# A change to a kernel

A Trainium2 kernel in Tile. Each change is traced through the code before it is run; then its result is given, and at the end why.

## The inputs

From the reference program:

~~~python
kernel_name = 'mk_decoder_postln_d1_seqx_r4_3c0ffb'
~~~

The reference program's inputs, by name, type and shape:

~~~text
x: float32 [16, 512, 256]
ctx_512: float32 [16, 64, 128]
L0_attn_pre_norm_w: float32 [256]
L0_attn_in_proj_w: float32 [768, 256]
L0_attn_short_w: float32 [768, 1, 3]
L0_attn_short_b: float32 [768]
L0_attn_log_poles: float32 [256, 16, 1]
L0_attn_residues: float32 [256, 16]
L0_attn_D_skip: float32 [256]
L0_attn_out_proj_w: float32 [256, 256]
L0_attn_post_norm_w: float32 [256]
L0_attn_l1_w: float32 [672, 256]
L0_attn_l2_w: float32 [672, 256]
L0_attn_l3_w: float32 [256, 672]
L0_xattn_Wk: float32 [256, 256]
L0_xattn_bk: float32 [256]
L0_xattn_Wq: float32 [256, 256]
L0_xattn_bq: float32 [256]
L0_xattn_Wv: float32 [256, 256]
L0_xattn_bv: float32 [256]
L0_xattn_Wck: float32 [128, 256]
L0_xattn_bck: float32 [256]
L0_xattn_Wcq: float32 [256, 256]
L0_xattn_bcq: float32 [256]
L0_xattn_Wcv: float32 [128, 256]
L0_xattn_bcv: float32 [256]
L0_xattn_Wp: float32 [256, 256]
L0_xattn_bp: float32 [256]
L0_ffn_U1: float32 [256, 64]
L0_ffn_V1: float32 [64, 1024]
L0_ffn_b1: float32 [1024]
L0_ffn_U2: float32 [1024, 64]
L0_ffn_V2: float32 [64, 256]
L0_ffn_b2: float32 [256]
~~~

## The kernel

This version passes the check below. Parts that the changes do not touch are left out, as marked.

~~~python
from contextlib import ExitStack
import concourse.bass as bass
import concourse.tile as tile
from concourse import mybir
from concourse._compat import with_exitstack
from concourse.masks import make_identity
F32 = mybir.dt.float32
I32 = mybir.dt.int32
AF = mybir.ActivationFunctionType
ALU = mybir.AluOpType
AX = mybir.AxisListType
PSUM = bass.MemoryType.PSUM
DRAM = bass.MemoryType.DRAM
P = 128
NEG = -1.0e30
HEADS = 16
HD = 16
SLOT = 32
VS = 17
VA = HEADS * VS + SLOT - VS + 1
class Buf:
    def __init__(self, cls):
        self.cls, self.seen, self.left, self.slot, self.t = cls, [], 0, None, None
# ... lines 24 to 35 left out
        self.n, self.engines, self.cost, self.lat, self.prio, self.fn = n, engines, cost, lat, prio, fn
        self.deps, self.users, self.bufs = set(), [], []
        self.ready, self.start, self.end, self.engine = 0.0, None, None, None
class Plan:
# ... lines 40 to 42 left out
        self.tiles, self.ops = tiles, []
    def op(self, engines, cost, fn, prio, r=(), w=(), lat=0.0, after=()):
        o = Op(len(self.ops), engines.split(), cost, lat, prio, fn)
        self.ops.append(o)
        o.deps.update(after)
        for items, writes in ((r, False), (w, True)):
            for item in items:
                b, part = item if isinstance(item, tuple) else (item, None)
                for p2, o2, w2 in b.seen:
                    if (writes or w2) and o2 is not o and (part is None or p2 is None or part == p2):
                        o.deps.add(o2)
                b.seen.append((part, o, writes))
                if b not in o.bufs:
                    o.bufs.append(b)
        return o
    def schedule(self):
# ... lines 59 to 68 left out
        events, left, done = [0.0], len(self.ops), []
# ... lines 70 to 82 left out
        while left:
# ... lines 84 to 87 left out
            for e in self.ENGINES:
                if until[e] > now:
                    continue
                kept, chosen = [], None
# ... lines 92 to 127 left out
        return sorted(done, key=lambda o: (o.start, o.n))
    def emit(self):
        for o in self.schedule():
            for b in o.bufs:
                b.t = self.tiles[b.cls][b.slot[1]]
            o.fn(o.engine)
@with_exitstack
def decoder_layer(
    ctx: ExitStack,
    tc: tile.TileContext,
    x: bass.AP,
    cross: bass.AP,
    pre_w: bass.AP,
    in_wT: bass.AP,
    conv_w: bass.AP,
    conv_b: bass.AP,
    poles: bass.AP,
    resid: bass.AP,
    skip: bass.AP,
    out_wT: bass.AP,
    post_w: bass.AP,
    l1T: bass.AP,
    l2T: bass.AP,
    l3T: bass.AP,
    wq: bass.AP,
    bq: bass.AP,
    wk: bass.AP,
    bk: bass.AP,
    wv: bass.AP,
    bv: bass.AP,
    wcq: bass.AP,
    bcq: bass.AP,
    wck: bass.AP,
    bck: bass.AP,
    wcv: bass.AP,
    bcv: bass.AP,
    wp: bass.AP,
    bp: bass.AP,
    u1: bass.AP,
    v1: bass.AP,
    b1: bass.AP,
    u2: bass.AP,
    v2: bass.AP,
    b2: bass.AP,
    out: bass.AP,
):
    nc = tc.nc
    B, T, D = x.shape
    TC, CC = cross.shape[1:]
    KD = D // P
    NT = T // P
# ... lines 179 to 191 stand in the diff
    make_identity(nc, ident)
    mask_qk = const.tile([P, P], F32, name="mask_qk")
    nc.gpsimd.memset(mask_qk, 0.0)
    nc.gpsimd.affine_select(
        out=mask_qk, in_=mask_qk, compare_op=ALU.is_ge, fill=NEG, base=0,
        pattern=[[-1, P]], channel_multiplier=1,
    )
    mhalf = const.tile([P, NT], F32, name="mhalf")
    nc.gpsimd.memset(mhalf, -0.5)
    hpad = dram.tile([D + 1, P], F32, name="hpad")
    yconv = dram.tile([NT, B, D, P], F32, name="yconv")
    gates = dram.tile([B, P, KD * T], F32, name="gates")
    weights = ctx.enter_context(tc.tile_pool(name="weights", bufs=1))
    def tiles(home, name, n, shape):
        return [home.tile(shape, F32, name=f"{name}{k}") for k in range(n)]
    def pe(n):
        return 0.037 + 0.00167 * n
    def tiled(n):
        return 0.17 + 0.00167 * n
    def dve(n):
        return 0.16 + n / 960.0
    def act(n, bias=False):
        return 0.18 + n / 1200.0 + (0.12 if bias else 0.0)
    def pool_(n):
        return 0.2 + n / 470.0
    TR = 0.58
    def copy(e, dst, src):
        if e == "DVE":
            nc.vector.tensor_copy(dst, src)
        else:
            nc.scalar.copy(dst, src)
    def rsqrt_op(small, col, scl, eps, prio):
        def fn(e):
            st = small.t
            nc.gpsimd.tensor_scalar(st[:, :, 8:9], st[:, :, col : col + 1], scl, eps, ALU.mult, ALU.add)
            nc.gpsimd.tensor_tensor(st[:, :, 8:9], st[:, :, 8:9], mhalf.unsqueeze(2), ALU.pow)
        plan.op("POOL", 1.4, fn, prio, r=[small], w=[(small, "r")])
    def rms_ops(x, prio):
        sq, junk = Buf("small"), Buf("junk")
        for c in range(NT):
            plan.op(
# ... lines 233 to 236 left out
                prio, r=[(x, c)], w=[(sq, c), junk],
            )
        rsqrt_op(sq, 0, 1.0 / D, 1e-6, prio)
        return sq
    def scale_ops(x, sq, prio, on="DVE"):
# ... lines 242 to 248 left out
    def transposed(src, view, prio, dst=None):
        dst = dst or Buf("xT")
        for k in range(KD):
            ps = Buf("mm")
            def tr(e, k=k, ps=ps):
                for c in range(NT):
                    nc.tensor.transpose(ps.t[:, bass.ts(c, P)], view(src.t)[:, c, bass.ts(k, P)], ident)
            plan.op("PE", TR, tr, prio, r=[src], w=[ps])
            plan.op(
                "ACT DVE", (act(T), dve(T)), lambda e, k=k, ps=ps: copy(e, dst.t[:, k, :], ps.t), prio,
                r=[ps], w=[(dst, k)],
            )
        return dst
    R8 = 8
    NR = D // HPG
    with ExitStack() as front:
# ... lines 265 to 267 left out
            "mm": tiles(fps, "fmm", 8, [P, T]),
            "x": tiles(fp_, "fx", 11, [P, R8 * P]),
            "row": tiles(fp_, "frow", 9, [P, T]),
            "state": tiles(fp_, "state", 2, [P, R8, HPG * B]),
            "small": tiles(fp_, "fsmall", 4, [P, NT, 10]),
# ... lines 273 to 277 left out
        plan = Plan(pool)
# ... lines 279 to 308 left out
        XV, HPAD, NEAR, INW, CW, LP, W = (Buf("none") for _ in range(7))
        pool["none"] = [None] * 7
        marks = []
        def at_seq(b):
            return marks[b : b + 1] if b >= 0 else ()
        def load_in(dst, src, prio, w, after=()):
            plan.op("SP", 0.4, lambda e: nc.sync.dma_start(out=dst, in_=src), prio, w=w, lat=4.0, after=after)
        def project(b):
# ... lines 317 to 339 left out
            xT = transposed(x_, lambda t: t, pr - 120, View("x", lambda t: t.rearrange("p (k n) -> p k n", k=KD)))
# ... lines 341 to 344 left out
                def mm(e, m=m, ps=ps):
                    for k in range(KD):
                        nc.tensor.matmul(
                            ps.t, inw[:, k, bass.ts(m, P)], xT.t[:, k, :], start=(k == 0), stop=(k == KD - 1)
                        )
# ... lines 350 to 395 left out
        for k, (dst, src) in enumerate(((lp, poles), (rs, resid))):
# ... lines 397 to 407 left out
        ps = Buf("mm")
        def turn_poles(e, ps=ps):
            for n, src in enumerate((lp, rs)):
                for c in range(HPG):
                    cols = ident.rearrange("p (q c r) -> p q c r", c=HPG, r=R8)[:, :, c, :]
# ... lines 413 to 420 left out
                "DVE", 0.25, lambda e, n=n, t=t, ps=ps: nc.vector.tensor_copy(t, ps.t[:, bass.ts(n, NR)]), 170,
                r=[ps], w=[(LP, f"T{n}")],
            )
        for k in range(KD):
            h = Buf("h")
            for n in range(NS):
# ... lines 427 to 434 left out
                def add(e, k=k, n=n, ee=ee, h=h):
# ... lines 436 to 448 left out
        plan.op(
            "SP", 0.4, lambda e: nc.sync.dma_start(out=hpad[D : D + 1, :], in_=zero_row), 160, w=[(HPAD, KD)],
            lat=3.0,
# ... lines 452 to 461 left out
        for blk in range(NR // R8):
# ... lines 463 to 465 left out
            for c in range(HPG):
                toe = View("x", lambda t: t.rearrange("p (d u) -> p d u", u=P))
                def load_toe(e, toe=toe, at=d0 + c * R8):
                    hp = hpad[at : at + R8, :]
                    src = bass.AP(hp.tensor, hp.offset, [[1, P], [1, R8 * P]])
                    nc.sync.dma_start(out=toe.t.rearrange("p d u -> p (d u)"), in_=src)
                early = blk * HPG + c < 5
                plan.op(
                    "SP", 0.4, load_toe, pc - 50, r=[HPAD], w=[toe], lat=4.0,
                    after=at_seq(4 + c if early else B - 1),
# ... lines 476 to 531 left out
            for c in range(HPG):
# ... lines 533 to 540 left out
                plan.op("PE", 1.0, toe_mm, pc + 10, r=[XV, toes[c]], w=[ys[c]])
            for par in range(2):
                def far_mm(e, par=par, ys=ys, st=st, far=far):
                    for rp in range(R8 // 2):
                        r = par * R8 // 2 + rp
                        for c in range(HPG):
                            part = slice(c * SLOT, c * SLOT + NS)
                            nc.tensor.matmul(
                                ys[c].t[bass.ts(par, 64), bass.ts(rp, P)], st.t[part, r, :], far.t[part, r, :],
                                start=False, stop=True, skip_group_check=True,
                            )
                plan.op("PE", 0.65, far_mm, pc + 10, r=[st, far], w=ys)
            for c in range(HPG):
                o = View("row", lambda t: t.rearrange("p (q u) -> p q u", u=P))
                plan.op(
                    "ACT DVE", (act(T), dve(T)),
# ... lines 557 to 561 left out
                for par in range(2):
                    plan.op(
                        "ACT", 0.1,
                        lambda e, c=c, o=o, par=par, d0=d0: nc.scalar.dma_start(
                            out=yconv.rearrange("j b d t -> (j b) d t")[
                                :, d0 + c * R8 + par * R8 // 2 : d0 + c * R8 + (par + 1) * R8 // 2, :
                            ],
                            in_=o.t[bass.ts(par, 64)],
                        ),
                        pc + 10, r=[o], lat=3.0,
                    )
        parts_ = [0]
        def fetch(dst, src):
            parts_[0] += 1
            n = parts_[0]
            load_in(dst, src, 450, [(W, n)], at_seq(min(2 + n // 4, B - 2)))
        def load(src, shape, name):
            t = weights.tile(shape, F32, name=name)
            fetch(t, src)
# ... lines 581 to 610 stand in the diff
            nc.gpsimd.memset(t, 0.0)
            for src, at in parts:
                for r in range(HPG):
                    rows_at = r * SLOT + at
# ... lines 615 to 628 stand in the diff
                plan.op(
                    "POOL", 2.0,
                    lambda e, k=k, wt=wt: nc.gpsimd.tensor_scalar(
                        wt[:, k, :], wt[:, k, :], postw[:, k : k + 1], None, ALU.mult
                    ),
                    900, r=[W],
                )
        u1_s = weights.tile([P, KD, 2, RANK], F32, name="u1_s")
        v1_s = weights.tile([P, NH // 2 * P], F32, name="v1_s")
        v2_s = weights.tile([P, D], F32, name="v2_s")
        v1_halves = v1.rearrange("r (p s n) -> s r p n", s=2, n=P)
        for n in range(2):
            half = bass.ts(n, RANK)
            fetch(u1_s[:, :, n, :], u1.rearrange("(k p) f -> p k f", p=P))
            fetch(v1_s[half, :].rearrange("r (p n) -> r p n", n=P), v1_halves[n])
            fetch(v2_s[half, :], v2)
        u1_s = u1_s.rearrange("p k s f -> p k (s f)")
        u2_s = rows(u2, "u2_s")
        b1_s = load(b1, [P, NH], "b1_s")
        b2_s = load(b2.to_broadcast([P, D]), [P, D], "b2_s")
        self_row = weights.tile([P, 1], F32, name="self_row")
        cross_row = weights.tile([P, 1], F32, name="cross_row")
        even = weights.tile([P, 1], F32, name="even")
        odd = weights.tile([P, 1], F32, name="odd")
        for t, col in ((self_row, ident[:, HD::SLOT]), (cross_row, ident[:, 0::SLOT])):
            nc.vector.tensor_reduce(t, col, AX.X, ALU.add)
        for t, r0 in ((even, 0), (odd, 1)):
            cols = ident.rearrange("p (a r s) -> p a r s", r=2, s=SLOT)[:, :, r0, :]
            nc.vector.tensor_reduce(t, cols, AX.XY, ALU.add)
        bck_even = weights.tile([P, G], F32, name="bck_even")
        bck_odd = weights.tile([P, G], F32, name="bck_odd")
        bias_p = load(bp.to_broadcast([P, D]), [P, D], "bias_p")
        bvt = weights.tile([P, 2, KD], F32, name="bvt")
        for n, src in enumerate((bv, bcv)):
# ... lines 663 to 669 stand in the diff
            nc.vector.tensor_tensor(bvt[:, 0, :], bvt[:, 0, :], bvt[:, 1, :], ALU.add)
        plan.op("DVE", 0.5, biases, 900, r=[W], w=[(W, "b")])
        bvb, ps = Buf("row"), Buf("mm")
        plan.op(
            "DVE", 0.4,
            lambda e: nc.vector.tensor_copy(
                bvb.t[:, 0 : KD * P].rearrange("p (k n) -> p k n", k=KD),
                bvt[:, 0, :].unsqueeze(2).to_broadcast([P, KD, P]),
            ),
            900, r=[W], w=[bvb],
        )
        def bias_mm(e):
            for k in range(KD):
                nc.tensor.matmul(
                    ps.t[:, 0:D], bvb.t[:, bass.ts(k, P)], wp_s[:, k, :], start=(k == 0), stop=(k == KD - 1)
                )
        plan.op("PE", 0.9, bias_mm, 900, r=[W, bvb], w=[ps])
        plan.op(
            "DVE", 0.4, lambda e: nc.vector.tensor_tensor(bias_p, ps.t[:, 0:D], bias_p, ALU.add), 900, r=[ps, W]
        )
        ctxT = weights.tile([CC, B * TC], F32, name="ctxT")
        cflat = cross.rearrange("b k c -> (b k) c")
        for n in range(B * TC // P):
            ct, ps_ = Buf("row"), Buf("mm")
            plan.op(
                "SP", 0.4, lambda e, n=n, ct=ct: nc.sync.dma_start(out=ct.t[:, 0:CC], in_=cflat[bass.ts(n, P), :]),
                900, w=[ct], lat=3.0, after=at_seq(4 + n),
            )
            plan.op(
                "PE", 0.15, lambda e, ct=ct, ps_=ps_: nc.tensor.transpose(ps_.t[:, 0:CC], ct.t[:, 0:CC], ident),
                900, r=[ct], w=[ps_],
            )
            plan.op(
                "ACT DVE", (0.3, 0.3), lambda e, n=n, ps_=ps_: copy(e, ctxT[:, bass.ts(n, P)], ps_.t[:, 0:CC]), 900,
                r=[ps_],
            )
        with tc.manual_schedule():
            plan.emit()
    kept = ctx.enter_context(tc.tile_pool(name="kept", bufs=1, reuse_waits="tile"))
    psum = ctx.enter_context(tc.tile_pool(name="ps", bufs=1, space=PSUM, reuse_waits="tile"))
    scale = 1.0 / float(HD) ** 0.5
    pool = {
        "scores": tiles(psum, "scores", 1, [P, HPG, T]),
        "av": tiles(psum, "av", 1, [P, T]),
        "mm": tiles(psum, "mm", 3, [P, T]),
        "xt": tiles(kept, "xt", 4, [P, NT, D]),
        "yt": tiles(kept, "yt", 2, [P, KD, T]),
# ... lines 717 to 725 stand in the diff
        "va": tiles(kept, "va", 2, [P, NT, VA]),
        "vc": tiles(kept, "vc", 2, [P, HEADS // 2, 2, SLOT]),
# ... lines 728 to 735 stand in the diff
    for t in pool["va"]:
        nc.gpsimd.memset(t, 0.0)
        nc.gpsimd.memset(t[:, :, 0 : HEADS * VS : VS], 1.0)
    for t in pool["vc"]:
# ... lines 740 to 745 stand in the diff
    gelus = [[] for _ in range(B + 3)]
    exps = [[] for _ in range(B + 3)]
    gelus_pe = [[] for _ in range(B + 3)]
    exps_pe = [[] for _ in range(B + 3)]
    def layernorm_ops(x, prio):
        small = Buf("small")
        for c in range(NT):
            def stats(e, c=c):
                nc.vector.bn_stats(small.t[:, c, 0:6], x.t[:, c, :])
                nc.vector.bn_aggr(small.t[:, c, 6:8], small.t[:, c, 0:6])
            plan.op("DVE", 0.6, stats, prio, r=[(x, c)], w=[(small, c)])
        rsqrt_op(small, 7, 1.0, 1e-5, prio)
        def shift(e):
            st = small.t
            nc.gpsimd.tensor_scalar(st[:, :, 9:10], st[:, :, 6:7], -1.0, None, ALU.mult)
            nc.gpsimd.tensor_tensor(st[:, :, 9:10], st[:, :, 9:10], st[:, :, 8:9], ALU.mult)
        plan.op("POOL", 0.5, shift, prio, w=[small])
        for c in range(NT):
            def norm(e, c=c):
                st = small.t
                nc.scalar.activation(
                    x.t[:, c, :], x.t[:, c, :], AF.Identity, bias=st[:, c, 9:10], scale=st[:, c, 8:9]
                )
            plan.op("ACT", act(D, True) + 0.05, norm, prio, r=[small], w=[(x, c)])
    def to_tokens(xT, w, res, prio):
        for cp in range(NT // 2):
            ps = Buf("mm")
            def mm(e, cp=cp, ps=ps):
                for cc in range(2):
                    for k in range(KD):
                        nc.tensor.matmul(
                            ps.t[:, bass.ts(cc, D)], xT.t[:, k, bass.ts(2 * cp + cc, P)], w[:, k, :],
                            start=(k == 0), stop=(k == KD - 1),
                        )
            plan.op("PE", 2 * KD * pe(D), mm, prio, r=[xT], w=[ps])
            add_op(ps, res, res, cp, prio)
    def add_op(ps, src, dst, cp, prio):
        def fn(e):
            sl = slice(2 * cp, 2 * cp + 2)
            nc.vector.tensor_tensor(
                dst.t[:, sl, :], ps.t.rearrange("p (c d) -> p c d", c=2), src.t[:, sl, :], ALU.add
            )
        w = [(dst, 2 * cp), (dst, 2 * cp + 1)]
        plan.op("DVE", dve(T), fn, prio, r=[ps] + ([] if src is dst else [src]), w=w)
    def add_row(x, row, prio):
        def fn(e):
            nc.gpsimd.tensor_tensor(x.t, x.t, row.unsqueeze(1).to_broadcast([P, NT, D]), ALU.add)
        plan.op("POOL", pool_(NT * D), fn, prio, w=[x])
    def first_block(b, after):
        p0, p1, p2 = (b - 2) * 1000 + 550, (b - 1) * 1000 + 100, (b - 1) * 1000 + 500
# ... lines 796 to 805 left out
        for k in range(KD):
            plan.op("SP", 0.1, lambda e, k=k: load_y(e, k), p0 - 500, w=[(yt, k)], lat=4.0)
        plan.op("SP", 0.1, load_g, p0 - 500, w=[gate], lat=4.0)
        plan.op("SP", 0.1, load_x, p0 - 500, w=[x_], lat=4.0)
        for k in range(KD):
            plan.op(
                "POOL", pool_(T),
                lambda e, k=k: nc.gpsimd.tensor_tensor(
                    yt.t[:, k, :], yt.t[:, k, :], gate.t[:, bass.ts(k, T)], ALU.mult
# ... lines 815 to 818 left out
        for cp in range(NT // 2):
            ps = Buf("mm")
            def outp(e, cp=cp, ps=ps):
                for cc in range(2):
                    for k in range(KD):
                        nc.tensor.matmul(
                            ps.t[:, bass.ts(cc, D)], yt.t[:, k, bass.ts(2 * cp + cc, P)], outw[:, k, :],
                            start=(k == 0), stop=(k == KD - 1),
                        )
            plan.op("PE", 2 * KD * pe(D), outp, p0, r=[yt], w=[ps], after=after)
            add_op(ps, x_, y1, cp, p0)
        sq = rms_ops(y1, p0)
        for cp in range(NT // 2):
            sl = slice(2 * cp, 2 * cp + 2)
            plan.op(
                "POOL", pool_(T),
                lambda e, sl=sl: nc.gpsimd.tensor_tensor(x_.t[:, sl, :], x_.t[:, sl, :], y1.t[:, sl, :], ALU.add),
                p0, r=[(y1, 2 * cp), (y1, 2 * cp + 1)], w=[(x_, 2 * cp), (x_, 2 * cp + 1)],
            )
        scale_ops(y1, sq, p0, "ACT")
        zT = transposed(y1, lambda t: t, p0)
        gT = Buf("gT")
        for f in range(NF):
            halves = []
            for w in (w_l1, w_l2):
                ps = Buf("mm")
# ... lines 845 to 851 stand in the diff
                halves.append(ps)
            pa, pb = halves
# ... lines 854 to 880 stand in the diff
    def attention(b, x_):
        p0, p1, p3 = (b - 1) * 1000 + 600, b * 1000, (b + 1) * 1000 + 50
# ... lines 883 to 889 stand in the diff
            ps = Buf("mm")
            def mm(e, jp=jp, ps=ps):
                for jj in range(2):
                    for k in range(KD):
                        nc.tensor.matmul(
                            ps.t[:, bass.ts(jj, D)], xT.t[:, k, bass.ts(2 * jp + jj, P)], wv_s[:, k, :],
                            start=(k == 0), stop=(k == KD - 1),
                        )
            plan.op("PE", 2 * KD * pe(D), mm, p0 + 40, r=[xT], w=[ps])
            plan.op(
                "ACT DVE", (act(T), dve(T)),
                lambda e, jp=jp, ps=ps: copy(
                    e,
                    va.t[:, 2 * jp : 2 * jp + 2, 1 : 1 + HEADS * VS].rearrange(
                        "p j (h s) -> p j h s", s=VS)[:, :, :, 0:HD],
                    ps.t.rearrange("p (j h d) -> p j h d", j=2, d=HD),
                ),
                p0 + 40, r=[ps], w=[(va, jp)],
            )
        ps = Buf("mm")
        def kc_mm(e, ps=ps):
            for g in range(G):
                nc.tensor.matmul(ps.t[:, bass.ts(g, TC)], wck_s[:, bass.ts(g, P)], ctb, start=True, stop=True)
        plan.op("PE", 1.0, kc_mm, p0, w=[ps], after=begun)
        kcs = Buf("kcs")
        plan.op(
            "DVE", dve(G * TC),
            lambda e, ps=ps: nc.vector.tensor_tensor(
                kcs.t, ps.t[:, 0 : G * TC].rearrange("p (g t) -> p g t", g=G),
                bck_s.unsqueeze(2).to_broadcast([P, G, TC]), ALU.add,
# ... lines 920 to 922 left out
        for half, (m, bck_m) in enumerate(((even, bck_even), (odd, bck_odd))):
            plan.op(
                "DVE", dve(G * TC),
                lambda e, half=half, m=m, bck_m=bck_m, ps=ps: nc.vector.scalar_tensor_tensor(
                    kcp.t[:, :, half, :], ps.t[:, 0 : G * TC].rearrange("p (g t) -> p g t", g=G), m,
                    bck_m.unsqueeze(2).to_broadcast([P, G, TC]), ALU.mult, ALU.add,
                ),
                p0, r=[ps], w=[(kcp, half)],
            )
        ps = Buf("mm")
        def vc_mm(e, ps=ps):
            for half in range(2):
                nc.tensor.matmul(ps.t[bass.ts(half, TC), 0:D], ctb, wcv_s, start=True, stop=True)
        plan.op("PE", 0.85, vc_mm, p0 + 45, w=[ps], after=begun)
        for half in range(2):
            part = bass.ts(half, TC)
            plan.op(
                "ACT DVE", (act(P), dve(P)),
                lambda e, half=half, part=part, ps=ps: copy(
                    e, vc.t[part, :, half, 1 : 1 + HD],
                    ps.t[part, 0:D].rearrange("p (h e d) -> p h e d", e=2, d=HD)[:, :, half, :],
# ... lines 944 to 967 stand in the diff
                r=[kcs], w=[(kk, "c")],
            )
            mx = Buf("maxes")
            ps_ = p1 + 10 * g
            for i in range(NT):
                n = (i + 1) * P
                first = TC if i < NT - 1 else 0
                sc = Buf("scores")
                def mm(e, i=i, n=n, first=first, sc=sc, q=q, kk=kk):
                    for r in range(HPG):
                        hd = bass.ts(r, SLOT)
                        nc.tensor.matmul(
                            sc.t[:, r, 0 : first + n], q.t[hd, bass.ts(i, P)], kk.t[hd, TC - first : TC + n],
                            start=True, stop=True,
                        )
                    if i == 0:
                        for r in range(HPG):
                            hd = bass.ts(r, SLOT)
                            nc.tensor.matmul(
                                sc.t[:, r, TC + P : TC + P + TC], q.t[hd, bass.ts(NT - 1, P)], kk.t[hd, 0:TC],
                                start=True, stop=True,
                            )
                plan.op("PE", tiled(first + n) + (0.27 if i == 0 else 0.0), mm, ps_, r=[q, kk], w=[sc])
                def mx_op(e, i=i, n=n, first=first, sc=sc, mx=mx):
                    if i == 0:
                        nc.vector.tensor_reduce(
                            mx.t[:, NT - 1, :, 0:1], sc.t[:, :, TC + P : TC + P + TC], AX.X, ALU.max, negate=True
                        )
                    diag = sc.t[:, :, first + i * P : first + n]
                    nc.vector.tensor_tensor(
                        diag, diag, mask_qk.unsqueeze(1).to_broadcast([P, HPG, P]), ALU.add
                    )
                    if first:
                        nc.vector.tensor_reduce(mx.t[:, i, :, 0:1], sc.t[:, :, 0:TC], AX.X, ALU.max, negate=True)
                    nc.vector.tensor_reduce(
                        mx.t[:, i, :, HD : HD + 1], sc.t[:, :, first : first + n], AX.X, ALU.max, negate=True
                    )
                cost = dve(HPG * P) + dve(HPG * n) + (dve(HPG * TC) if first else 0) + (dve(HPG * TC) if i == 0 else 0)
                plan.op("DVE", cost, mx_op, ps_ - 5, r=[sc], w=[mx])
            ps = Buf("mm")
            def mx_t(e, ps=ps, mx=mx):
                for i in range(NT):
                    nc.tensor.transpose(ps.t[:, bass.ts(i, P)], mx.t[:, i, :, :], ident)
            plan.op("PE", TR, mx_t, ps_ - 5, r=[mx], w=[ps])
            qa, cqa = Buf("q"), Buf("q")
            for row, dst in ((self_row, qa), (cross_row, cqa)):
                plan.op(
                    "DVE", dve(T) + 0.05,
                    lambda e, row=row, dst=dst, ps=ps, q=q: nc.vector.scalar_tensor_tensor(
# ... lines 1017 to 1020 left out
            av = Buf("av")
            pb_ = p1 + 10 * g + 20
            for j in range(NT):
                n = T - j * P
                sc, ex = Buf("scores"), Buf("exl" if j < 2 else "exs")
                def mm(e, j=j, n=n, sc=sc, kk=kk, qa=qa):
                    for r in range(HPG):
                        hd = bass.ts(r, SLOT)
                        nc.tensor.matmul(
                            sc.t[:, r, 0:n], kk.t[hd, TC + j * P : TC + (j + 1) * P], qa.t[hd, j * P :],
                            start=True, stop=True,
                        )
                exps_pe[b + 1].append(plan.op("PE", tiled(n), mm, pb_, r=[kk, qa], w=[sc]))
                def view(ex, n=n):
                    return ex.t[:, 0 : HPG * n].rearrange("p (r n) -> p r n", r=HPG)
                exps[b + 1].append(plan.op(
                    "ACT", act(HPG * n),
# ... lines 1038 to 1040 left out
                    pb_ - 5, r=[sc], w=[ex],
                ))
                plan.op(
                    "POOL", 0.65,
                    lambda e, ex=ex, view=view: nc.gpsimd.affine_select(
                        out=view(ex)[:, :, 0:P], in_=view(ex)[:, :, 0:P], compare_op=ALU.is_ge, fill=0.0, base=0,
                        pattern=[[0, HPG], [1, P]], channel_multiplier=-1,
                    ),
                    pb_ - 5, w=[ex],
                )
                def wm(e, j=j, n=n, g=g, ex=ex, av=av, view=view):
                    for r in range(HPG):
                        h = g * HPG + r
                        nc.tensor.matmul(
                            av.t[bass.ts(r, SLOT), j * P :], va.t[:, j, h * VS : h * VS + SLOT], view(ex)[:, r, :],
                            start=(j == 0), stop=(j == NT - 1),
                        )
                plan.op("PE", tiled(n), wm, pb_ - 6, r=[va, ex], w=[av])
            sc, ex = [Buf("mm"), Buf("mm")], Buf("exs")
            def cm(e, g=g, sc=sc, cqa=cqa):
                for rp in range(HPG // 2):
                    hd = bass.ts(rp, 2 * SLOT)
                    nc.tensor.matmul(sc[rp].t, kcp.t[hd, g, :, :], cqa.t[hd, :], start=True, stop=True)
            exps_pe[b + 1].append(plan.op("PE", tiled(T), cm, pb_, r=[kcp, cqa], w=sc))
            for rp in range(HPG // 2):
                exps[b + 1].append(plan.op(
                    "ACT", act(T),
                    lambda e, rp=rp, sc=sc, ex=ex: nc.scalar.activation(
                        ex.t[:, bass.ts(rp, T)], sc[rp].t, AF.Exp, scale=scale
                    ),
                    pb_ - 5, r=[sc[rp]], w=[(ex, rp)],
                ))
            cav = Buf("mm")
            def cwm(e, g=g, ex=ex, cav=cav):
                for rp in range(HPG // 2):
                    nc.tensor.matmul(
                        cav.t[bass.ts(rp, 2 * SLOT), :], vc.t[:, g * HPG // 2 + rp, :, :], ex.t[:, bass.ts(rp, T)],
# ... lines 1078 to 1108 stand in the diff
    def ffn(b, x_):
        p3, p4 = (b + 1) * 1000 + 60, (b + 1) * 1000 + 400
        x2T = transposed(x_, lambda t: t, p3)
        add_row(x_, b2_s, p4)
        ps, pT = Buf("mm"), Buf("row")
        def pt(e, ps=ps):
            for k in range(KD):
                nc.tensor.matmul(ps.t, u1_s[:, k, :], x2T.t[:, k, :], start=(k == 0), stop=(k == KD - 1))
        plan.op("PE", KD * pe(T), pt, p3, r=[x2T], w=[ps])
        plan.op("ACT DVE", (act(T), dve(T)), lambda e, ps=ps: copy(e, pT.t, ps.t), p3, r=[ps], w=[pT])
        acc = Buf("av")
        for fp in range(NH // 2):
            hp = [Buf("mm"), Buf("mm")]
            def hm(e, fp=fp, hp=hp):
                for s in range(2):
                    half = bass.ts(s, RANK)
                    nc.tensor.matmul(hp[s].t, v1_s[half, bass.ts(fp, P)], pT.t[half, :], start=True, stop=True)
            gelus_pe[b + 2].append(plan.op("PE", tiled(T), hm, p3, r=[pT], w=hp))
            hT = [Buf("row"), Buf("row")]
            for s in range(2):
                f = 2 * fp + s
                gelus[b + 2].append(plan.op(
                    "ACT", act(T, True),
                    lambda e, f=f, src=hp[s], dst=hT[s]: nc.scalar.activation(
                        dst.t, src.t, AF.Gelu_apprx_tanh, bias=b1_s[:, f : f + 1]
                    ),
                    p3, r=[hp[s]], w=[hT[s]],
# ... lines 1136 to 1142 left out
            plan.op("PE", tiled(T), qm, p3 - 1, r=hT, w=[acc])
        qT = Buf("row")
        plan.op("ACT DVE", (act(T), dve(T)), lambda e: copy(e, qT.t, acc.t), p3, r=[acc], w=[qT])
        for cp in range(NT // 2):
            ps = Buf("mm")
            def om(e, cp=cp, ps=ps):
                for cc in range(2):
                    nc.tensor.matmul(
                        ps.t[:, bass.ts(cc, D)], qT.t[:, bass.ts(2 * cp + cc, P)], v2_s, start=True, stop=True
                    )
            plan.op("PE", 2 * pe(D), om, p4, r=[qT], w=[ps])
            add_op(ps, x_, x_, cp, p4)
# ... lines 1155 to 1186 left out
def kernel(**inputs):
# ... lines 1188 to 1191 left out
    at = {k[len("L0_attn_"):]: v for k, v in a.items() if k.startswith("L0_attn_")}
# ... lines 1193 to 1195 left out
    kd = x.shape[2] // P
# ... lines 1197 to 1237 left out
    for name, v in args:
        v = np.ascontiguousarray(v)
        arrays[f"in_{name}"] = v
        aps.append(nc.dram_tensor(f"in_{name}", v.shape, mybir.dt.from_np(v.dtype), kind="ExternalInput").ap())
    aps.append(nc.dram_tensor("out_0", x.shape, F32, kind="ExternalOutput").ap())
# ... lines 1243 to 1246 left out
~~~

## The check

Each version is built for the chip and then run in the instruction-level simulator with its race detector on. The run must end, and the outputs must be finite and agree with the reference within bounds. A version can fail by a data race, a semaphore race, a deadlock, NaN or inf, wrong values, a read of memory that it has not written, or a refusal by the build. The simulator fills memory that was never written with NaN and refuses most reads of bytes that still belong to an earlier tile. Tile gives a tile its slot at its first write; tiles of one tag take their slots in the order in which the code first writes them, while other ready work may be reordered; a deadlock over slots is found when the kernel is built.

## Change 1, to the kernel above

~~~diff
--- before.py
+++ after.py
@@ -179,13 +179,13 @@
     NZ = 3 * KD
     NS = poles.shape[2]
     FF = l1T.shape[1]
-    FT = 112
-    NF = FF // FT
+    NF = FF // P
+    FE = FF - NF * P
     RANK, DFF = v1.shape
     NH = DFF // P
     G = HEADS * SLOT // P
     HPG = HEADS // G
-    assert T == 512 and D == 256 and TC == 64 and CC == P and B <= 32 and FF == NF * FT
+    assert T == 512 and D == 256 and TC == 64 and CC == P and B <= 32 and FE == P // NT
     const = ctx.enter_context(tc.tile_pool(name="const", bufs=1))
     dram = ctx.enter_context(tc.tile_pool(name="dram", bufs=1, space=DRAM))
     ident = const.tile([P, P], F32, name="ident")
@@ -581,30 +581,28 @@
             return t
         def rows(src, name):
             return load(src.rearrange("(k p) f -> p k f", p=P), [P, src.shape[0] // P, src.shape[1]], name)
+        def heads_in(src, kk, dst):
+            flat = Buf("row")
+            parts_[0] += 1
+            n = parts_[0]
+            plan.op(
+                "SP", 0.4, lambda e: nc.sync.dma_start(out=flat.t, in_=src[bass.ts(kk, P), :]), 450, w=[flat],
+                lat=4.0, after=at_seq(2 + n // 4),
+            )
+            plan.op(
+                "POOL", 0.8,
+                lambda e: nc.gpsimd.tensor_copy(
+                    dst, flat.t.rearrange("p (h s) -> p h s", s=SLOT)[:, :, 1 : 1 + HD]
+                ),
+                450, r=[flat], w=[(W, n)],
+            )
         def slotted(parts, k, name):
             t = weights.tile([P, k, HEADS, SLOT], F32, name=name)
             if len(parts) == 1:
                 nc.gpsimd.memset(t, 0.0)
             for src, at in parts:
                 for kk in range(k):
-                    flat = Buf("row")
-                    parts_[0] += 1
-                    n = parts_[0]
-                    plan.op(
-                        "SP", 0.4,
-                        lambda e, flat=flat, src=src, kk=kk: nc.sync.dma_start(
-                            out=flat.t, in_=src[bass.ts(kk, P), :]
-                        ),
-                        450, w=[flat], lat=4.0, after=at_seq(2 + n // 4),
-                    )
-                    plan.op(
-                        "POOL", 0.8,
-                        lambda e, t=t, kk=kk, at=at, flat=flat: nc.gpsimd.tensor_copy(
-                            t[:, kk, :, at : at + HD],
-                            flat.t.rearrange("p (h s) -> p h s", s=SLOT)[:, :, 1 : 1 + HD],
-                        ),
-                        450, r=[flat], w=[(W, n)],
-                    )
+                    heads_in(src, kk, t[:, kk, :, at : at + HD])
             return t.rearrange("p k h s -> p k (h s)")
         def slotted_bias(parts, name):
             t = weights.tile([P, G], F32, name=name)
@@ -615,14 +613,24 @@
                     fetch(t[rows_at : rows_at + HD, :], src[r * SLOT + 1 : r * SLOT + 1 + HD, :])
             return t
         wqc_s = slotted([(wq, 0), (wcq, HD)], KD, "wqc_s")
-        wk_s = slotted([(wk, 0)], KD, "wk_s")
+        wk_s = weights.tile([P, KD, D], F32, name="wk_s")
+        for kk in range(KD):
+            heads_in(wk, kk, wk_s[:, kk, :].rearrange("p (h d) -> p h d", d=HD))
         wck_s = slotted([(wck, HD)], 1, "wck_s")[:, 0, :]
         wv_s, wcv_s, wp_s = rows(wv, "wv_s"), load(wcv, [CC, D], "wcv_s"), rows(wp, "wp_s")
         bqc_s = slotted_bias([(bq, 0), (bcq, HD)], "bqc_s")
-        bk_s = slotted_bias([(bk, 0)], "bk_s")
+        bk_s = weights.tile([P, KD], F32, name="bk_s")
+        for n in range(2):
+            for r in range(HPG):
+                at = n * HPG * HD + r * HD
+                fetch(bk_s[at : at + HD, :], bk[r * SLOT + 1 : r * SLOT + 1 + HD, n::2])
         bck_s = slotted_bias([(bck, HD)], "bck_s")
         outw, w_l1, w_l2 = rows(out_wT, "outw"), rows(l1T, "w_l1"), rows(l2T, "w_l2")
-        w_l3 = load(l3T.rearrange("(n p) f -> p n f", p=FT), [FT, NF, D], "w_l3")
+        w_l3 = load(l3T[0 : NF * P, :].rearrange("(n p) f -> p n f", p=P), [P, NF, D], "w_l3")
+        w_l3e = weights.tile([P, NT, D], F32, name="w_l3e")
+        nc.gpsimd.memset(w_l3e, 0.0)
+        for c in range(NT):
+            fetch(w_l3e[bass.ts(c, FE), c, :], l3T[NF * P :, :])
         postw = load(post_w, [P, KD], "postw")
         for k in range(KD):
             for wt in (w_l1, w_l2):
@@ -663,7 +671,6 @@
             for k in range(KD):
                 fetch(bvt[:, n, k : k + 1], src[:, bass.ts(k, P)].rearrange("o p -> p o"))
         def biases(e):
-            nc.vector.tensor_scalar(bk_s, bk_s, self_row, None, ALU.add)
             nc.vector.tensor_scalar(bck_s, bck_s, cross_row, None, ALU.add)
             nc.vector.tensor_scalar(bck_even, bck_s, even, None, ALU.mult)
             nc.vector.tensor_scalar(bck_odd, bck_s, odd, None, ALU.mult)
@@ -717,9 +724,10 @@
         "gate": tiles(kept, "gate", 1, [P, KD * T]),
         "y1": tiles(kept, "y1", 1, [P, NT, D]),
         "xT": tiles(kept, "xT", 4, [P, KD, T]),
-        "gT": tiles(kept, "gT", 1, [FT, NF, T]),
+        "gT": tiles(kept, "gT", 1, [P, NF, T]),
+        "gE": tiles(kept, "gE", 1, [P, P]),
         "row": tiles(kept, "row", 7, [P, T]),
-        "q": tiles(kept, "q", 9, [P, T]),
+        "q": tiles(kept, "q", 7, [P, T]),
         "keys": tiles(kept, "keys", 5, [P, TC + T]),
         "kcs": tiles(kept, "kcs", 2, [P, G, TC]),
         "kcp": tiles(kept, "kcp", 2, [P, G, 2, TC]),
@@ -728,8 +736,10 @@
         "maxes": tiles(kept, "maxes", 2, [P, NT, HPG, SLOT]),
         "exl": tiles(kept, "exl", 2, [P, HPG * T]),
         "exs": tiles(kept, "exs", 2, [P, HPG * T // 2]),
-        "ytok": tiles(kept, "ytok", 1, [P, NT, HEADS, HD]),
-        "yc": tiles(kept, "yc", 1, [P, NT, HPG, HD]),
+        "nd": tiles(kept, "nd", 5, [P, T]),
+        "sums": tiles(kept, "sums", 2, [P // 2, P]),
+        "dn": tiles(dram, "dn", 2, [2, 2 * P, T]),
+        "di": tiles(dram, "di", 2, [2, 2 * HPG, T]),
         "junk": tiles(kept, "junk", 1, [P, D]),
         "small": tiles(kept, "small", 8, [P, NT, 10]),
     }
@@ -740,6 +750,9 @@
         nc.gpsimd.memset(t, 0.0)
         nc.gpsimd.memset(t[0:TC, :, 0, 0:1], 1.0)
         nc.gpsimd.memset(t[TC:P, :, 1, 0:1], 1.0)
+    for t in pool["keys"]:
+        nc.gpsimd.memset(t, 0.0)
+        nc.vector.tensor_scalar(t, t, self_row, None, ALU.add)
     for t in pool["maxes"]:
         nc.gpsimd.memset(t, 0.0)
     plan = Plan(pool)
@@ -845,7 +858,7 @@
                 def mm(e, f=f, w=w, ps=ps):
                     for k in range(KD):
                         nc.tensor.matmul(
-                            ps.t[0:FT, :], w[:, k, bass.ts(f, FT)], zT.t[:, k, :],
+                            ps.t, w[:, k, bass.ts(f, P)], zT.t[:, k, :],
                             start=(k == 0), stop=(k == KD - 1),
                         )
                 gelus_pe[b].append(plan.op("PE", KD * pe(T), mm, p1, r=[zT], w=[ps]))
@@ -854,27 +867,49 @@
             ge = Buf("row")
             gelus[b].append(plan.op(
                 "ACT", act(T),
-                lambda e, pa=pa, ge=ge: nc.scalar.activation(ge.t[0:FT, :], pa.t[0:FT, :], AF.Gelu_apprx_tanh),
+                lambda e, pa=pa, ge=ge: nc.scalar.activation(ge.t, pa.t, AF.Gelu_apprx_tanh),
                 p1, r=[pa], w=[ge],
             ))
             plan.op(
                 "DVE", dve(T),
                 lambda e, f=f, pb=pb, ge=ge: nc.vector.tensor_tensor(
-                    gT.t[:, f, :], pb.t[0:FT, :], ge.t[0:FT, :], ALU.mult
+                    gT.t[:, f, :], pb.t, ge.t, ALU.mult
                 ),
                 p1, r=[pb, ge], w=[(gT, f)],
             )
+        ps, ge, gE = Buf("mm"), Buf("row"), Buf("gE")
+        def mm_e(e, ps=ps):
+            for n, w in enumerate((w_l1, w_l2)):
+                for k in range(KD):
+                    for c in range(NT):
+                        nc.tensor.matmul(
+                            ps.t[bass.ts(c, FE), bass.ts(n, P)], w[:, k, NF * P :], zT.t[:, k, bass.ts(c, P)],
+                            start=(k == 0), stop=(k == KD - 1),
+                        )
+        gelus_pe[b].append(plan.op("PE", 1.2, mm_e, p1, r=[zT], w=[ps]))
+        gelus[b].append(plan.op(
+            "ACT", act(P),
+            lambda e, ps=ps, ge=ge: nc.scalar.activation(ge.t[:, 0:P], ps.t[:, 0:P], AF.Gelu_apprx_tanh), p1,
+            r=[ps], w=[ge],
+        ))
+        plan.op(
+            "DVE", dve(P),
+            lambda e, ps=ps, ge=ge: nc.vector.tensor_tensor(gE.t, ps.t[:, P : 2 * P], ge.t[:, 0:P], ALU.mult), p1,
+            r=[ps, ge], w=[gE],
+        )
         for cp in range(NT // 2):
             ps = Buf("mm")
             for cc in range(2):
-                for fh in range(2):
-                    def mm(e, cp=cp, cc=cc, fh=fh, ps=ps):
-                        for f in range(fh * NF // 2, (fh + 1) * NF // 2):
+                for fs in ((0, 1, 2), (3, 4, 5)):
+                    def mm(e, c=2 * cp + cc, cc=cc, fs=fs, ps=ps):
+                        for f in fs:
                             nc.tensor.matmul(
-                                ps.t[:, bass.ts(cc, D)], gT.t[:, f, bass.ts(2 * cp + cc, P)], w_l3[:, f, :],
-                                start=(f == 0), stop=(f == NF - 1),
+                                ps.t[:, bass.ts(cc, D)],
+                                gT.t[:, f, bass.ts(c, P)] if f < NF else gE.t,
+                                w_l3[:, f, :] if f < NF else w_l3e[:, c, :],
+                                start=(f == 0), stop=(f == NF),
                             )
-                    plan.op("PE", NF // 2 * pe(D), mm, p2, r=[gT], w=[ps])
+                    plan.op("PE", 3 * pe(D), mm, p2, r=[gT, gE], w=[ps])
             add_op(ps, x_, x_, cp, p2)
         layernorm_ops(x_, p2)
         return x_
@@ -883,7 +918,7 @@
         xT = transposed(x_, lambda t: t, p0)
         begun = [o for _, o, w in xT.seen if w]
         add_row(x_, bias_p, p0 + 100)
-        va, vc, kcp, ytok = Buf("va"), Buf("vc"), Buf("kcp"), Buf("ytok")
+        va, vc, kcp, yT = Buf("va"), Buf("vc"), Buf("kcp"), Buf("xT")
         ctb = ctxT[:, bass.ts(b, TC)]
         keys = [Buf("keys") for _ in range(G)]
         for jp in range(NT // 2):
@@ -944,24 +979,34 @@
                 ),
                 p0 + 45, r=[ps], w=[(vc, half)],
             )
+        def project(dst, w, cols, bias, prio):
+            ps = Buf("mm")
+            def mm(e):
+                for k in range(KD):
+                    nc.tensor.matmul(ps.t, w[:, k, cols], xT.t[:, k, :], start=(k == 0), stop=(k == KD - 1))
+            plan.op("PE", KD * pe(T), mm, prio, r=[xT], w=[ps])
+            def ev(e):
+                if e == "DVE":
+                    nc.vector.tensor_scalar(dst.t, ps.t, bias, None, ALU.add)
+                else:
+                    nc.scalar.activation(dst.t, ps.t, AF.Identity, bias=bias)
+            plan.op("ACT DVE", (act(T, True), dve(T)), ev, prio, r=[ps], w=[dst])
         for g in range(G):
             pq = p0 + 10 * g
             q, kk = Buf("q"), keys[g]
-            for w, bias, dst, key in ((wqc_s, bqc_s, q, None), (wk_s, bk_s, kk, "k")):
-                ps = Buf("mm")
-                def mm(e, g=g, w=w, ps=ps):
-                    for k in range(KD):
-                        nc.tensor.matmul(
-                            ps.t, w[:, k, bass.ts(g, P)], xT.t[:, k, :], start=(k == 0), stop=(k == KD - 1)
+            if g % 2 == 0:
+                kd = Buf("row")
+                project(kd, wk_s, bass.ts(g // 2, P), bk_s[:, g // 2 : g // 2 + 1], pq)
+                for n in range(2):
+                    for r in range(HPG):
+                        plan.op(
+                            "SP", 0.4,
+                            lambda e, kd=kd, k2=keys[g + n], n=n, r=r: nc.sync.dma_start(
+                                out=k2.t[r * SLOT : r * SLOT + HD, TC:], in_=kd.t[bass.ts(n * HPG + r, HD), :]
+                            ),
+                            pq, r=[kd], w=[(keys[g + n], r)], lat=2.5,
                         )
-                plan.op("PE", KD * pe(T), mm, pq, r=[xT], w=[ps])
-                def ev(e, g=g, bias=bias, dst=dst, key=key, ps=ps):
-                    to = dst.t[:, TC:] if key else dst.t
-                    if e == "DVE":
-                        nc.vector.tensor_scalar(to, ps.t, bias[:, g : g + 1], None, ALU.add)
-                    else:
-                        nc.scalar.activation(to, ps.t, AF.Identity, bias=bias[:, g : g + 1])
-                plan.op("ACT DVE", (act(T, True), dve(T)), ev, pq, r=[ps], w=[(dst, key)])
+            project(q, wqc_s, bass.ts(g, P), bqc_s[:, g : g + 1], pq)
             plan.op(
                 "POOL", pool_(TC),
                 lambda e, g=g, kk=kk: nc.gpsimd.tensor_copy(kk.t[:, 0:TC], kcs.t[:, g, :]), pq,
@@ -1078,31 +1123,67 @@
                         start=True, stop=True,
                     )
             plan.op("PE", tiled(T), cwm, pb_ - 6, r=[vc, ex], w=[cav])
-            yc = Buf("yc")
-            for src, dst in ((av, None), (cav, yc)):
-                ysb, ps, rd = Buf("row"), Buf("mm"), Buf("small")
+            if g % 2 == 0:
+                nums, inv, sm = [Buf("nd"), Buf("nd")], [Buf("nd"), Buf("nd")], Buf("sums")
+                dn, di = Buf("dn"), Buf("di")
+            for n, src in enumerate((av, cav)):
+                ysb = Buf("row")
                 plan.op(
                     "ACT DVE", (act(T), dve(T)), lambda e, src=src, ysb=ysb: copy(e, ysb.t, src.t), pb_ - 7,
                     r=[src], w=[ysb],
                 )
-                def nt(e, ysb=ysb, ps=ps):
-                    for i in range(NT):
-                        nc.tensor.transpose(ps.t[:, bass.ts(i, P)], ysb.t[:, bass.ts(i, P)], ident)
-                plan.op("PE", TR, nt, pb_ - 7, r=[ysb], w=[ps])
-                def div(e, g=g, dst=dst, ps=ps, rd=rd):
-                    nv = ps.t.rearrange("p (i r s) -> p i r s", i=NT, s=SLOT)
-                    rv = rd.t[:, :, 0:HPG].unsqueeze(3)
-                    nc.vector.reciprocal(rv, nv[:, :, :, 0:1])
-                    nc.vector.tensor_tensor(
-                        dst.t if dst else ytok.t[:, :, g * HPG : (g + 1) * HPG, :],
-                        nv[:, :, :, 1 : 1 + HD], rv.to_broadcast([P, NT, HPG, HD]), ALU.mult,
+                plan.op(
+                    "SP", 0.4,
+                    lambda e, n=n, g=g, ysb=ysb, dn=dn: nc.sync.dma_start(
+                        out=dn.t[n, bass.ts(g % 2, P), :], in_=ysb.t
+                    ),
+                    pb_ - 7, r=[ysb], w=[(dn, (n, g % 2))], lat=3.0,
+                )
+            if g % 2:
+                def by_slot(dn):
+                    return dn.t.rearrange("n (h s) q -> n h s q", s=SLOT)
+                plan.op(
+                    "SP", 0.4,
+                    lambda e, sm=sm, dn=dn: nc.sync.dma_start(
+                        out=sm.t, in_=by_slot(dn)[:, :, 0, :].rearrange("n h (c q) -> (n h) c q", q=P)
+                    ),
+                    pb_ - 7, r=[dn], w=[sm], lat=3.0,
+                )
+                plan.op("DVE", 1.2, lambda e, sm=sm: nc.vector.reciprocal(sm.t, sm.t), pb_ - 7, w=[sm])
+                plan.op(
+                    "SP", 0.4,
+                    lambda e, sm=sm, di=di: nc.sync.dma_start(
+                        out=di.t.rearrange("n h (c q) -> (n h c) q", q=P), in_=sm.t
+                    ),
+                    pb_ - 7, r=[sm], w=[di], lat=3.0,
+                )
+                for n in range(2):
+                    plan.op(
+                        "SP", 0.4,
+                        lambda e, n=n, num=nums[n], dn=dn: nc.sync.dma_start(
+                            out=num.t, in_=by_slot(dn)[n, :, 1 : 1 + HD, :]
+                        ),
+                        pb_ - 7, r=[dn], w=[nums[n]], lat=3.0,
                     )
-                plan.op("DVE", 0.75, div, pb_ - 7, r=[ps], w=[rd, dst or (ytok, g)])
-            def add_c(e, g=g, yc=yc):
-                yg = ytok.t[:, :, g * HPG : (g + 1) * HPG, :]
-                nc.gpsimd.tensor_tensor(yg, yg, yc.t, ALU.add)
-            plan.op("POOL", 0.75, add_c, pb_ - 7, r=[yc], w=[(ytok, g)])
-        yT = transposed(ytok, lambda t: t.rearrange("p c h d -> p c (h d)"), p3)
+                    plan.op(
+                        "SP", 0.4,
+                        lambda e, n=n, inv=inv[n], di=di: nc.sync.dma_start(
+                            out=inv.t, in_=di.t[n].unsqueeze(1).to_broadcast([2 * HPG, HD, T])
+                        ),
+                        pb_ - 7, r=[di], w=[inv[n]], lat=3.0,
+                    )
+                    plan.op(
+                        "POOL", 1.3,
+                        lambda e, num=nums[n], inv=inv[n]: nc.gpsimd.tensor_tensor(num.t, num.t, inv.t, ALU.mult),
+                        pb_ - 7, r=[inv[n]], w=[nums[n]],
+                    )
+                plan.op(
+                    "POOL", 1.3,
+                    lambda e, g=g, nums=nums: nc.gpsimd.tensor_tensor(
+                        yT.t[:, g // 2, :], nums[0].t, nums[1].t, ALU.add
+                    ),
+                    pb_ - 7, r=nums, w=[(yT, g // 2)],
+                )
         to_tokens(yT, wp_s, x_, p3)
         layernorm_ops(x_, p3)
         return begun
~~~

### Trace

1. Hunks in order.
   - Constants: `FT` goes; `NF = FF // P`, `FE = FF - NF * P`, with an assert `FE == P // NT`.
   - Loader: `heads_in` is factored out of `slotted` (front tag "row", marks `W`).
   - `wk_s` becomes dense [P, KD, D], `bk_s` [P, KD], `w_l3` [P, NF, D], and a zeroed `w_l3e` [P, NT, D] is added.
   - `biases` loses the `bk_s` add.
   - Pools: gT widens, gE is new, q drops 9 to 7, ytok and yc go, and nd 5, sums 2, DRAM dn 2 and di 2 arrive.
   - `keys` tiles get a memset plus `self_row`.
   - Gated block: five full blocks plus `mm_e` in one "mm" bank.
   - Attention: `project`, eight key DMAs per even g, and a division through DRAM into `yT` (tag "xT").

2. Sizes. NT = 512/128 = 4, so FE must be 32. The old assert gives FF = 112·NF, and the fixed tuples (0,1,2),(3,4,5) with `stop=(f == NF)` need NF = 5. FF = 672 = 6·112 = 5·128 + 32 satisfies both. The printed code does not state FF elsewhere; a different value would stop the build.

3. `mm_e`: does a start flag clear another group's partial sum? Order is n, k, c. For n=0,k=0 the four matmuls start at partitions 0, 32, 64, 96, one quadrant each, columns 0:128. k=1 adds to each. Only then does n=1,k=0 start at columns 128:256, clearing bits of finished groups, whose data stays. The Trainium skill's PSUM page states that a start clears bits, not data, per bank and quadrant written, so the open groups are independent.

4. Edge product. gE row 32c+f holds feature 640+f of token chunk c. `w_l3e[bass.ts(c, FE), c, :]` holds rows 640..671 and the rest of slice c is memset to zero. For c=0 rows 32..127 of gE multiply zeros; for c=3 rows 0..95 do. gE is written over all [128,128], so no NaN meets a zero. The chain is f=0 start, f=5 stop, over two plan ops that both write ps and hence keep order; cc=1 starts after cc=0 ends. The plan read list names gT and gE.

5. Loader closures. Is a late-bound variable wrong? Each call of `heads_in` has its own flat, src, kk, dst, n. The destination for wk is [128,16,16], the source `[:, :, 1:17]` of [128,16,32] likewise. Shapes agree.

6. Key bias. `at` = 64n + 16r covers 0,16,...,112: all 128 rows. Columns `n::2` of the four give groups n and n+2, that is column g//2 for g=0 and 2. In `kd`, rows 64n+16r belong to head r of group g+n. The DMA takes `bass.ts(n * HPG + r, HD)`: n=0,r=0 rows 0:16; n=1,r=3 rows 112:128 to keys[g+1] rows 96:112. Correct.

7. Who writes the remaining key rows? Formerly row 16 of each slot was 1 from the bias and rows 17..31 were zero. Now memset plus `self_row` gives ones where p%32 = 16, because `ident[:, HD::SLOT]` sums to 1 there. DMAs touch only rows 0..15 in columns TC:. The kcs copy touches only 0:TC. Slot reuse therefore preserves the ones and zeros. The loop starts before the plan's ops, and `self_row` was reduced earlier.

8. Are key readers ordered behind four DMAs and the copy? Parts 0..3 and "c" are each written, and `r=[q, kk]` has part None, so all are dependencies. The tiles also carry tracked accesses to the same tile objects; each SP DMA waits for the evacuation of `kd` by a semaphore Tile makes.

9. Numerators. For even g, ysb goes to dn rows 0:128, for odd g to 128:256, for n=0 (av) and n=1 (cav). All 2·256 rows are written by four DMAs before `r=[dn]` runs. ysb is a full 128-row copy; rows 17..31 of a slot are neighbours or zero columns of va or vc, finite and not taken.

10. Sums. `by_slot(dn)[:, :, 0, :]` is [2,8,512], strides 131072 and 16384; 8·16384 = 131072, so (n h) merges. The result is [16,4,128] against `sm.t` [64,128]. Flat order gives partition (n·8+h)·4+c, 8192 elements each. Row 0 of a slot is the ones column: va at h·17, vc at index 0. Reciprocal in place covers 64×128. The store into `(n h c) q` of di, [2,8,512], is contiguous and inverse to the load.

11. Could the build refuse the rank difference? The same occurs for `num.t` [128,512] against [8,16,512] and for inv. Element counts and flat order match in all three. The printed passing DMAs have matching shapes where visible, so this is not settled by them; the Trainium skill does not say. The SBUF side keeps partitions in dim 0, and the stepped dims are all on DRAM, which is the legal side. This remains a risk.

12. Heads after division. num row h·16+d is value d of head h in the pair; inv row h·16+d repeats di[n,h]. `yT[:, g//2, :]` then holds heads 8(g//2)+h, the order the ytok transposition gave to `wp_s`. Both k slices are written at g=1 and g=3 before `to_tokens` reads `r=[xT]`. GpSimd touches only SBUF.

13. DRAM ordering. Can the read of dn pass the writes? SP order would not protect it: the skill's DMA page says that DMAs on one engine are not ordered and that the completion semaphore must be awaited. dn and di are Tile DRAM tiles, read through their own views, so Tile tracks write→read and, on reuse of the two slots, read→write.

14. Space per partition. Changes: wk −2048, w_l3 −1024, w_l3e +4096, gT −2048, gE +512, q −4096, ytok −4096, yc −1024, nd +10240, sums +1024: +1536, with bk_s still padded to 32 bytes. The kept pool adds to 161792. Weights with B=16 and DFF=1024 add to about 48000, const 1056: 210848 against 212992. It fits by 2144 under these values. DFF larger by 1024 would already have overflowed the passing version. PSUM remains 4+1+3 = 8 banks.

15. Slots. A pair needs 4 nd of 5, 2 keys of 5, and yT one of 4 xT. The scheduler picks these in Python; its lines are left out. In the printed lines no cycle appears.

16. Weighing. Values, initial bytes and orderings hold. The riskiest new access is the DRAM round trip of dn and di, closed by Tile's tracking and the plan's `r=[dn]`, `r=[di]`. The residual risks are the unmatched DMA ranks and tight SBUF. The forecast is a pass.

Verdict before the run: it passes the check (chance of passing: 77 in 100).

### Result

The version passed the check.

## Why change 1 passed

A near version was refused by the build:

~~~text
ValueError: Not enough space for pool "kept" with 164 kb per partition, max_allocated=0 in MemoryType.SB. There was 162.9375 kb per partition left
  Pool allocated at kernel.py:714
  line 1314, in kernel: decoder_layer(tc, *aps)
~~~

From that version to this one (the hunks that bear on the fault; 5 others are left out):

~~~diff
--- before.py
+++ after.py
@@ -628,7 +628,8 @@
         outw, w_l1, w_l2 = rows(out_wT, "outw"), rows(l1T, "w_l1"), rows(l2T, "w_l2")
         w_l3 = load(l3T[0 : NF * P, :].rearrange("(n p) f -> p n f", p=P), [P, NF, D], "w_l3")
-        w_l3e = weights.tile([P, D], F32, name="w_l3e")
+        w_l3e = weights.tile([P, NT, D], F32, name="w_l3e")
+        nc.gpsimd.memset(w_l3e, 0.0)
         for c in range(NT):
-            fetch(w_l3e[bass.ts(c, FE), :], l3T[NF * P :, :])
+            fetch(w_l3e[bass.ts(c, FE), c, :], l3T[NF * P :, :])
         postw = load(post_w, [P, KD], "postw")
         for k in range(KD):
@@ -727,5 +728,5 @@
         "gE": tiles(kept, "gE", 1, [P, P]),
         "row": tiles(kept, "row", 7, [P, T]),
-        "q": tiles(kept, "q", 9, [P, T]),
+        "q": tiles(kept, "q", 7, [P, T]),
         "keys": tiles(kept, "keys", 5, [P, TC + T]),
         "kcs": tiles(kept, "kcs", 2, [P, G, TC]),
@@ -736,6 +737,8 @@
         "exl": tiles(kept, "exl", 2, [P, HPG * T]),
         "exs": tiles(kept, "exs", 2, [P, HPG * T // 2]),
-        "nd": tiles(kept, "nd", 6, [P, T]),
+        "nd": tiles(kept, "nd", 5, [P, T]),
         "sums": tiles(kept, "sums", 2, [P // 2, P]),
+        "dn": tiles(dram, "dn", 2, [2, 2 * P, T]),
+        "di": tiles(dram, "di", 2, [2, 2 * HPG, T]),
         "junk": tiles(kept, "junk", 1, [P, D]),
         "small": tiles(kept, "small", 8, [P, NT, 10]),
~~~

The change could most easily have broken on SBUF space. It adds "nd" and "sums" to pool "kept" and a [P, NT, D] `w_l3e` to the weights. It stays inside the limit through `"q": tiles(kept, "q", 7, [P, T])` and `"nd": tiles(kept, "nd", 5, [P, T])`.

The near version kept 9 "q" and 6 "nd" tiles, and the message refuses "kept" at 164 kb with 162.9375 kb left. Each [P, T] F32 tile costs 2048 bytes per partition. Two fewer "q" and one fewer "nd" remove 6 KiB, giving 158 KiB. The larger `w_l3e` takes 3 KiB from what is left, giving 159.9375 KiB. The margin is 1.9375 KiB, or 1984 bytes. The deciding rule, pools within the per-partition space, comes from the message.

In hunks left out above, the near version has the SBUF-side views `slots(k2.t[:, TC:])[:, 0:HD, :]` and `slots(ysb.t)[:, 1 : 1 + HD, :]`. The definition of `slots` is not printed; if it splits the partitions, a later dim steps partitions, which the skill's DMA page says mis-addresses on the chip. That was not run, because the build stopped first. This version uses one DMA per head for the keys, and splits the slots of the numerators and sums only on the DRAM tile `dn`, whose round trip is ordered by `r=[dn]` and `r=[di]` and Tile's tracking.

The trace in hindsight. Step 14 decided it: its 161792 bytes for "kept" equals the 158 KiB derived from the message. Its "It fits by 2144" is false; the margin is 1984 bytes.

Step 2 gives too little reason for "a different value would stop the build": FF = 1568 is 14·112 and 12·128 + 32, so the printed assert would accept it. What would stop that value is space, since NF = 12 widens "gT" alone by 7·2048 = 14336 bytes, more than the margin.

Step 15 rested on the left-out scheduler. The pass settles the DMA rank doubt of step 11, the SBUF doubt and, for this input, the slot doubt.

To carry over. When a change swaps pool tiles and enlarges a weight tile near the SBUF limit, add up in bytes both the pool's growth and the space that the earlier pools take from it.
